# A change to a kernel

A Trainium2 kernel in raw Bass. Each change is traced through the code before it is run; then its result is given, and at the end why.

## The inputs

From the reference program:

~~~python
kernel_name = 'mk_vit_tower_cls_d4_tok_img768_r4_22caa5'
~~~

The reference program's inputs, by name, type and shape:

~~~text
x: float32 [64, 3, 84, 84]
cls_tok: float32 [1, 1, 192]
L0_tok_conv_w: float32 [192, 3, 16, 16]
L0_tok_conv_b: float32 [192]
L0_tok_pos_table: float32 [1024, 192]
L0_attn_qA: float32 [192, 48]
L0_attn_qB: float32 [48, 192]
L0_attn_kA: float32 [192, 48]
L0_attn_kB: float32 [48, 192]
L0_attn_vA: float32 [192, 48]
L0_attn_vB: float32 [48, 192]
L0_attn_o_w: float32 [192, 192]
L0_ffn_gate_w: float32 [192, 32]
L0_ffn_gate_b: float32 [32]
L0_ffn_w1: float32 [32, 192, 768]
L0_ffn_b1: float32 [32, 768]
L0_ffn_w2: float32 [32, 768, 192]
L0_ffn_b2: float32 [32, 192]
L1_attn_qkv_w: float32 [2304, 192]
L1_attn_proj_w: float32 [192, 768]
L1_attn_proj_b: float32 [192]
L1_attn_tab_kv: float32 [30, 64]
L1_attn_tab_kh: float32 [30, 64]
L1_attn_tab_vv: float32 [30, 64]
L1_attn_tab_vh: float32 [30, 64]
L1_ffn_Wg: float32 [192, 8]
L1_ffn_W1: float32 [8, 192, 768]
L1_ffn_b1: float32 [8, 768]
L1_ffn_W2: float32 [8, 768, 192]
L1_ffn_b2: float32 [8, 192]
L2_attn_qkv_w: float32 [576, 192]
L2_attn_proj_w: float32 [192, 192]
L2_attn_proj_b: float32 [192]
L2_attn_rand_matrix: float32 [12, 16, 32]
L2_ffn_ln1_g: float32 [192]
L2_ffn_ln1_b: float32 [192]
L2_ffn_in_w: float32 [576, 192]
L2_ffn_in_b: float32 [576]
L2_ffn_out_w: float32 [192, 192]
L2_ffn_out_b: float32 [192]
L2_ffn_mlp_w1: float32 [192, 768]
L2_ffn_mlp_b1: float32 [768]
L2_ffn_mlp_w2: float32 [768, 192]
L2_ffn_mlp_b2: float32 [192]
L2_ffn_ln2_g: float32 [192]
L2_ffn_ln2_b: float32 [192]
L2_ffn_gate_w: float32 [4, 192]
L2_ffn_gate_b: float32 [4]
L2_ffn_exp_w1: float32 [4, 192, 768]
L2_ffn_exp_b1: float32 [4, 768]
L2_ffn_exp_w2: float32 [4, 768, 192]
L2_ffn_exp_b2: float32 [4, 192]
L3_attn_Wq: float32 [192, 192]
L3_attn_bq: float32 [192]
L3_attn_Wk: float32 [192, 192]
L3_attn_bk: float32 [192]
L3_attn_Wv: float32 [192, 192]
L3_attn_bv: float32 [192]
L3_attn_Wo: float32 [192, 192]
L3_attn_bo: float32 [192]
L3_ffn_g1: float32 [192]
L3_ffn_b1: float32 [192]
L3_ffn_g2: float32 [192]
L3_ffn_b2: float32 [192]
L3_ffn_Wr: float32 [192]
L3_ffn_br: float32 []
L3_ffn_Wq: float32 [192, 192]
L3_ffn_bq: float32 [192]
L3_ffn_Wk: float32 [192, 192]
L3_ffn_bk: float32 [192]
L3_ffn_Wv: float32 [192, 192]
L3_ffn_bv: float32 [192]
L3_ffn_Wo: float32 [192, 192]
L3_ffn_bo: float32 [192]
L3_ffn_Wm: float32 [192, 192]
L3_ffn_bm: float32 [192]
L3_ffn_W1: float32 [192, 768]
L3_ffn_bf1: float32 [768]
L3_ffn_W2: float32 [768, 192]
L3_ffn_bf2: float32 [192]
~~~

## The kernel

This version passes the check below. Parts that the changes do not touch are left out, as marked.

~~~python
import numpy as np
import concourse.bass as bass
from concourse import mybir
from contextlib import ExitStack
F32 = mybir.dt.float32
F32R = mybir.dt.float32r
I32 = mybir.dt.int32
ALU = mybir.AluOpType
ACT = mybir.ActivationFunctionType
AX = mybir.AxisListType
D = 192
DA = 128
DB = D - DA
IMG, SLOT = 64, 26
SIDE = 5
TOK = IMG * SLOT
TILES = TOK // 128
# ... lines 18 to 28 left out
        self.sem, self.at = sem, at
class Attention:
    def __init__(self, dram, kind, H, d, G, qk, qcol, vcol, C, dve_steps, scale=1.0, bias=None, vb=None, ob=None,
                 no=2, R=96, NC=2, low_rank=False, mix=False):
        self.dram, self.kind, self.H, self.d, self.G = dram, kind, H, d, G
        self.qk, self.qcol, self.vcol, self.C, self.dve_steps = qk, qcol, vcol, C, dve_steps
        self.scale, self.bias, self.vb, self.ob, self.no = scale, bias, vb, ob, no
        self.no_q = 4 if kind == "performer" else NC
        self.R, self.NC, self.HCH, self.low_rank, self.mix = R, NC, H // NC, low_rank, mix
class Columns:
    def __init__(self, spec):
        self.at, self.n = {}, 0
# ... lines 41 to 48 left out
SHAPE_COLS = Columns([("ident", 128), ("head16", 6), ("head32", 3), ("head64", 2), ("cos", SLOT), ("sin", SLOT),
# ... lines 50 to 61 left out
def vit_tower(nc, a, out, stop=99):
# ... lines 63 to 65 left out
    def pb(name):
        return ctx.enter_context(nc.psum_tensor(name, [128, 512], F32))
    signals = {}
    def signal(name, start=START):
        signals[name] = Signal(ctx.enter_context(nc.semaphore(name)), start)
        return signals[name]
    with ctx:
        h_tok = sb("h_tok", [128, TILES, D])
        y_tok = sb("y_tok", [128, TILES, D])
        n_tok = sb("n_tok", [128, TILES, D])
# ... lines 76 to 92 left out
        AW, NARROW, MIXED_END = 5760, 2304, 3584
# ... lines 94 to 118 left out
        at = ExitStack()
        wp_hi = sb("wp_hi", [128, AW], F32R, at)
        wp_lo = sb("wp_lo", [128, AW], F32R, at)
        xs = sb("xs", [128, 3, 2, 128], F32R, at)
# ... lines 123 to 125 left out
        wp_raw = sb("wp_raw", [128, AW], scope=rw)
        low = sb("low", [48, 3 * 256 + 5 * D], scope=rw)
        rw.close()
        q_t = sb("q_t", [128, 4 * 424], scope=at)
        k_t = sb("k_t", [128, 4, 416], scope=at)
        k_x = sb("k_x", [128, 12 * 416], scope=at)
        v_x = sb("v_x", [128, 2 * 1536 + 128], scope=at)
        z_t = [sb(f"z_t{j}", [128, 12, SLOT], scope=at) for j in range(2)]
        p_t = [sb(f"p_t{j}", [128, 12, 32], scope=at) for j in range(2)]
# ... lines 135 to 140 left out
        rel_a = sb("rel_a", [128, 12, 32], scope=at)
        at.close()
        bank = [pb(f"bank{j}") for j in range(8)]
# ... lines 144 to 152 left out
        phases = []
        def base(**adds):
            b = {k: signals[k].at for k in adds}
            for k, v in adds.items():
                signals[k].at += v
            return b
# ... lines 159 to 180 left out
        def conv_phase():
            b = base(job_full=TILES, job_used=TILES)
            def tensor(pe):
                pe.wait_ge(s["conv_in"].sem, 32)
                PC = PIX // 128
                def product(t, c):
                    nc.tensor.matmul(bank[t % 8][:, 0:D], pix[:, c, 128 * t:128 * t + 128], conv_w[:, c, :],
                                     start=c == 0, stop=False)
                def bias(t):
                    nc.tensor.matmul(bank[t % 8][:, 0:D], conv_row[0:1, 128 * t:128 * t + 128],
                                     conv_row[0:1, TOK:TOK + D], start=False, stop=True)\
                        .then_inc(s["job_full"].sem, 1)
                for c in range(PC):
                    pe.wait_ge(pix_in[c], 16)
                    for t in range(8):
                        product(t, c)
                for t in range(8):
                    bias(t)
                for t in range(8, TILES):
                    pe.wait_ge(s["job_used"].sem, b["job_used"] + t - 7)
                    for c in range(PC):
                        product(t, c)
                    bias(t)
            def vector(dve):
                dve.wait_ge(s["consts_in"].sem, 16 * CONSTS)
                for t in range(TILES):
                    dve.wait_ge(s["job_full"].sem, b["job_full"] + t + 1)
                    nc.vector.tensor_tensor(h_tok[:, t, :], bank[t % 8][:, 0:D], tok0[:, t, :],
                                            ALU.add).then_inc(s["job_used"].sem, 1)
            phases.append(dict(tensor=tensor, vector=vector))
        def norm_phase(src, dst, *others):
            b = base(dve_step=2 * TILES + 2, act_step=1, scale_full=1)
            ON_DVE = 7
            def vector(dve):
                for t in range(TILES):
                    nc.vector.bn_stats(stats[:, t, :], src[:, t, :]).then_inc(s["dve_step"].sem, 1)
                for t in range(TILES):
                    dve.wait_ge(s["dve_step"].sem, b["dve_step"] + t + 1)
                    nc.vector.bn_aggr(mv[:, t, :], stats[:, t, :]).then_inc(s["dve_step"].sem, 1)
                dve.wait_ge(s["dve_step"].sem, b["dve_step"] + 2 * TILES)
                nc.vector.tensor_scalar(rstd[:, 0, :], mv[:, :, 1], LN_EPS, None,
                                        ALU.add).then_inc(s["dve_step"].sem, 1)
                dve.wait_ge(s["act_step"].sem, b["act_step"] + 1)
                nc.vector.reciprocal(rstd[:, 2, :], rstd[:, 1, :]).then_inc(s["dve_step"].sem, 1)
                dve.wait_ge(s["dve_step"].sem, b["dve_step"] + 2 * TILES + 2)
                nc.vector.scalar_tensor_tensor(rstd[:, 3, :], mv[:, :, 0], -1.0, rstd[:, 2, :], ALU.mult,
                                               ALU.mult).then_inc(s["scale_full"].sem, 1)
                for t in range(ON_DVE):
                    nc.vector.tensor_scalar(dst[:, t, :], src[:, t, :], mv[:, t, 0:1], rstd[:, 2, t:t + 1],
                                            ALU.subtract, ALU.mult)
            def scalar(act):
                preload(ACT.Sqrt)
                act.wait_ge(s["dve_step"].sem, b["dve_step"] + 2 * TILES + 1)
                nc.scalar.activation(rstd[:, 1, :], rstd[:, 0, :], ACT.Sqrt).then_inc(s["act_step"].sem, 1)
                act.wait_ge(s["scale_full"].sem, b["scale_full"] + 1)
                for t in range(ON_DVE, TILES):
                    nc.scalar.activation(dst[:, t, :], src[:, t, :], ACT.Identity, bias=rstd[:, 3, t:t + 1],
                                         scale=rstd[:, 2, t:t + 1])
            phases.append(beside(dict(vector=vector, scalar=scalar), *others))
        def transpose_b(o, x):
            ident = shp[:, SHAPE_COLS["ident"]]
# ... lines 242 to 254 stand in the diff
                    for j in range(n):
                        y = src[:, t0 + j, :]
                        nc.tensor.transpose(pa[:, 128 * j:128 * j + 128], y[:, 0:DA], ident)
                        ins = transpose_b(pbk[:, 128 * j:128 * j + 128], y)
                    ins.then_inc(s["t_full"].sem, 1)
            def scalar(act):
                def root(i):
                    t0, n = TBLK[i]
                    act.wait_ge(s["dve_step"].sem, b["dve_step"] + 2 * (t0 + n) + i + 1)
                    nc.scalar.activation(rstd[:, 1, t0:t0 + n], rstd[:, 0, t0:t0 + n], ACT.Sqrt)\
                        .then_inc(s["root"].sem, 1)
                def normalise(i):
                    t0, n = TBLK[i]
                    act.wait_ge(s["scale_full"].sem, b["scale_full"] + i + 1)
                    for t in range(t0, t0 + n):
                        ins = nc.scalar.activation(src[:, t, :], norm_of[:, t, :], ACT.Identity,
                                                   bias=rstd[:, 3, t:t + 1], scale=rstd[:, 2, t:t + 1])
                    ins.then_inc(s["normed"].sem, 1)
                def high(i):
                    t0, n = TBLK[i]
                    act.wait_ge(s["t_full"].sem, b["t_full"] + i + 1)
                    for part in range(2):
                        src_p = banks(i, n)[part]
                        c = slice(128 * t0, 128 * (t0 + n))
                        for o in ((feat[:, part, c],) if ln else ((xa_hi, xb)[part][:, c],)):
                            if ln:
                                g = DATA_COLS.lo(ln) + part
                                ins = nc.scalar.activation(o, src_p, ACT.Identity, bias=dat[:, g + 2:g + 3],
                                                           scale=dat[:, g:g + 1])
                            else:
                                ins = nc.scalar.activation(o, src_p, ACT.Identity)
                    ins.then_inc(s["hi_full"].sem, 1)
                if norm_of is not None:
                    preload(ACT.Sqrt)
                    root(0)
# ... lines 290 to 295 stand in the diff
                    normalise(2)
                    normalise(3)
                else:
                    high(0)
                for i in range(1, 4):
                    high(i)
            def vector(dve):
                def statistics(i):
                    t0, n = TBLK[i]
                    first = b["dve_step"] + 2 * t0 + i
                    for t in range(t0, t0 + n):
                        nc.vector.bn_stats(stats[:, t, :], norm_of[:, t, :]).then_inc(s["dve_step"].sem, 1)
# ... lines 308 to 331 left out
                for i, (t0, n) in enumerate(TBLK):
# ... lines 333 to 341 left out
                    nc.vector.tensor_tensor(xb[64:128, c], vb, xb[64:128, c].bitcast(F32), ALU.subtract)\
                        .then_inc(s["lo_full"].sem, 1)
# ... lines 344 to 347 left out
        def five(o, wh, wl, xh, xl, xbt, w_first, start=True, stop=True):
            parts = [(wh[0], xh), (wh[0], xl), (wl[0], xh), (wh[1], xbt), (wl[1], xbt)]
# ... lines 350 to 353 left out
        def gates(E, g_col, gb_col, kind):
# ... lines 355 to 360 left out
            def logits(pe):
                pe.wait_ge(s["dve_step"].sem, b["dve_step"] + 2)
                NJ = TOK // 4
                for j in range(4):
                    c = slice(NJ * j, NJ * (j + 1))
                    five(bank[j][0:E, 0:NJ], [gw_hi[:, 0, 0:E], gw_hi[:, 1, 0:E]],
                         [gw_lo[:, 0, 0:E], gw_lo[:, 1, 0:E]], xa_hi[:, c], xa_lo[:, c], xb[:, c], True)\
                        .then_inc(s["job_full"].sem, 1)
                pe.wait_ge(s["job_used"].sem, b["job_used"] + 4)
# ... lines 370 to 377 left out
                ins.then_inc(s["job_full"].sem, 1)
            def turn(pe):
                pe.wait_ge(s["job_full"].sem, b["job_full"] + 6)
# ... lines 381 to 386 left out
            def exponents(act):
                NJ = TOK // 4
                for j in range(4):
                    act.wait_ge(s["job_full"].sem, b["job_full"] + j + 1)
                    nc.scalar.activation(gate_t[0:E, NJ * j:NJ * (j + 1)], bank[j][0:E, 0:NJ], ACT.Identity)\
                        .then_inc(s["job_used"].sem, 1)
# ... lines 393 to 397 left out
            def keep_turned(act):
                for t in range(TILES):
                    act.wait_ge(s["t_full"].sem, b["t_full"] + t + 1)
                    nc.scalar.activation(gate_t[0:E, 128 * t:128 * t + 128], bank[1 + t % 3][0:E, 0:128],
                                         ACT.Identity).then_inc(s["t_used"].sem, 1)
            def vector(dve):
# ... lines 404 to 408 left out
                dve.wait_ge(s["job_full"].sem, b["job_full"] + 5)
# ... lines 410 to 412 left out
                def first_of(eq_src, target, dst):
                    order = shp[:, SHAPE_COLS["order8"]][:, 0:E].unsqueeze(1).to_broadcast(n3)
# ... lines 415 to 453 left out
                dve.sem_inc(s["job_full"].sem, 1)
            return dict(tensor=(logits, turn), scalar=(exponents, keep_turned), vector=vector)
        def expert_weights(E, dram, after):
            b = base(w_split=4 * E, w_in0=16 * ((E + 1) // 2), w_in1=16 * (E // 2))
            def sync(sp):
                sp.wait_ge(s[after[0]].sem, after[1])
                for e in range(min(E, 2)):
                    sp.dma_start(raw[e][:, :], dram[e]).then_inc((s["w_in0"], s["w_in1"])[e].sem, 16)
            def gpsimd(pool):
                split_weights(pool, b, 0, 0, 0)
            return dict(sync=sync), dict(gpsimd=gpsimd), b
        def split_weights(pool, b, e, j, i, before_low=None):
# ... lines 466 to 475 left out
            nc.gpsimd.tensor_tensor(w1_lo[j][:, :, :], r1, w1_hi[j][:, :, :].bitcast(F32),
                                    ALU.subtract).then_inc(s["w_split"].sem, 1)
            pool.wait_ge(s["w_split"].sem, b["w_split"] + 4 * e + 2)
            nc.gpsimd.tensor_tensor(w2[j][:, :, D:2 * D], r2, w2[j][:, :, 0:D].bitcast(F32),
                                    ALU.subtract).then_inc(s["w_split"].sem, 1)
        def experts_phase(E, dram, b1_col, b2_col, res, func, weights, gating=None):
# ... lines 482 to 495 left out
            def sync(sp):
                if E > 2:
                    with sp.Fori(0, E // 2 - 1) as i:
                        for j in range(2):
                            sp.wait_ge(s["w_split"].sem, b["w_split"] + 4 * (2 * i + j + 1))
                            sp.dma_start(raw[j][:, :], dram[bass.ds(2 * i + j + 2, 1)]
                                         .rearrange("o p n -> p (o n)")).then_inc(w_in[j].sem, 16)
            def gpsimd(pool):
                def next_weights(e, j, i):
                    pool.wait_ge(s["h_split"].sem, b["h_split"] + 24 * e + 12)
                    def before_low():
                        pool.wait_ge(s["h_split"].sem, b["h_split"] + 24 * e + 24)
                        hold(pool)
                    split_weights(pool, b, e + 1, j, i, before_low)
                if E > 1:
                    next_weights(0, 1, 0)
                    with pool.Fori(0, E // 2 - 1) as i:
                        for j in range(2):
                            next_weights(2 * i + 1 + j, j, i + 1)
# ... lines 515 to 584 left out
            def vector(dve):
# ... lines 586 to 592 left out
                def split(e, j, k):
# ... lines 594 to 599 left out
                    for m in range(HC):
# ... lines 601 to 606 left out
                        nc.vector.tensor_tensor(hid_lo[k % 2][:, m, 0:w], h,
                                                hid_hi[k % 2][:, m, 0:w].bitcast(F32),
                                                ALU.subtract).then_inc(s["h_split"].sem, 1)
# ... lines 610 to 632 left out
        def quantise_phase(x):
# ... lines 634 to 637 left out
            def tensor(pe):
                pe.wait_ge(s["dve_step"].sem, b["dve_step"] + 1)
                nc.tensor.transpose(bank[0][0:1, 0:128], top, shp[:, SHAPE_COLS["ident"]])\
                    .then_inc(s["t_full"].sem, 1)
                pe.wait_ge(s["dve_step"].sem, b["dve_step"] + 4)
                nc.tensor.matmul(bank[1][:, 0:1], row[0:1, ROW_COLS["ones"]], one[0:1, :], start=True, stop=True)\
                    .then_inc(s["job_full"].sem, 1)
            def vector(dve):
                link = chain(dve, s["dve_step"], [b["dve_step"]])
                link(nc.vector.tensor_reduce(top, v, AX.X, ALU.max, apply_absolute_value=True))
                dve.wait_ge(s["t_full"].sem, b["t_full"] + 1)
                link(nc.vector.tensor_reduce(one[0:1, :], bank[0][0:1, 0:128], AX.X, ALU.max))
                link(nc.vector.tensor_scalar(one[0:1, :], one[0:1, :], 1.0 / 127.0, None, ALU.mult))
                link(nc.vector.tensor_scalar(one[0:1, :], one[0:1, :], 1e-8, None, ALU.max))
                dve.wait_ge(s["job_full"].sem, b["job_full"] + 1)
                link(nc.vector.tensor_copy(sc, bank[1][:, 0:1]))
                link(nc.vector.reciprocal(inv, sc))
                magic = 1.5 * 2.0 ** 23
                link(nc.vector.tensor_scalar(q, v, inv, magic, ALU.mult, ALU.add))
                link(nc.vector.tensor_scalar(q, q, magic, 127.0, ALU.subtract, ALU.min))
                link(nc.vector.tensor_scalar(q, q, -128.0, sc, ALU.max, ALU.mult))
                link(nc.vector.tensor_tensor(q, q, v, ALU.subtract))
                nc.vector.tensor_tensor(v, v, q, ALU.add)
            phases.append(dict(tensor=tensor, vector=vector))
        def route_phase():
# ... lines 663 to 674 left out
            def sync(sp):
                sp.wait_ge(s["phase_done"].sem, 3 * ROUTE[0])
                sp.dma_start(k_x[0:IMG, 1800:1800 + SLOT * SLOT], a["earlier"]).then_inc(s["bridge"].sem, 16)
                sp.wait_ge(s["job_used"].sem, b["job_used"] + 4)
                sp.dma_start(turn_d[0:1, :], s_row).then_inc(s["bridge"].sem, 16)
                sp.wait_ge(s["bridge"].sem, b["bridge"] + 32)
                sp.dma_start(s26, by_image(0)).then_inc(s["bridge"].sem, 16)
                sp.wait_ge(s["dve_step"].sem, b["dve_step"] + 9)
                sp.dma_start(by_image(1), w26).then_inc(s["bridge"].sem, 16)
                sp.dma_start(by_image(2), m26).then_inc(s["bridge"].sem, 16)
                sp.wait_ge(s["bridge"].sem, b["bridge"] + 80)
                sp.dma_start(w_row, turn_d[1:2, :]).then_inc(s["bridge"].sem, 16)
                sp.dma_start(m_row, turn_d[2:3, :]).then_inc(s["bridge"].sem, 16)
            def tensor(pe):
                pe.wait_ge(s["dve_step"].sem, b["dve_step"] + 2)
                for j in range(4):
                    c = slice(NJ * j, NJ * (j + 1))
                    five(bank[j][0:2, 0:NJ], [gw_hi[:, 0, 0:2], gw_hi[:, 1, 0:2]],
                         [gw_lo[:, 0, 0:2], gw_lo[:, 1, 0:2]], xa_hi[:, c], xa_lo[:, c], xb[:, c], True)\
                        .then_inc(s["job_full"].sem, 1)
                pe.wait_ge(s["bridge"].sem, b["bridge"] + 112)
                for x in range(12):
                    r, j = BROADCAST[x]
                    pe.wait_ge(s["job_used"].sem, b["job_used"] + (4 if x < 4 else x + 1))
                    src = (w_row, s_row, m_row)[r]
                    nc.tensor.matmul(bank[4 + x % 4][:, 0:NJ], row[0:1, ROW_COLS["ones"]],
                                     src[:, NJ * j:NJ * (j + 1)], start=True, stop=True).then_inc(s["job_full"].sem, 1)
            def scalar(act):
                for j in range(4):
                    act.wait_ge(s["job_full"].sem, b["job_full"] + j + 1)
                    nc.scalar.activation(s_row[:, NJ * j:NJ * (j + 1)], bank[j][0:1, 0:NJ], ACT.Sigmoid,
                                         bias=row[0:1, ROW_COLS.lo("L3_br"):ROW_COLS.lo("L3_br") + 1])\
                        .then_inc(s["job_used"].sem, 1)
            def vector(dve):
# ... lines 709 to 731 left out
                for x in range(12):
                    r, j = BROADCAST[x]
                    dve.wait_ge(s["job_full"].sem, b["job_full"] + 4 + x + 1)
# ... lines 735 to 737 left out
                    if r == 0:
                        nc.vector.tensor_tensor(o_f[:, 0:NJ], feat[:, 0, c], p, ALU.mult)
                        link(nc.vector.tensor_tensor(o_f[:, NJ:2 * NJ], feat[:, 1, c], p, ALU.mult))
                        nc.vector.tensor_reduce(pool[:, :, mc], o_f[:, 0:2 * NJ].rearrange(
                            "p (c m t) -> p c m t", c=2, t=SLOT), AX.X, ALU.add).then_inc(s["job_used"].sem, 1)
                        dve.wait_ge(s["job_used"].sem, b["job_used"] + 4 + x + 1)
                        link(nc.vector.memset(sml[:, 140:141], 0.0))
                    elif r == 1:
# ... lines 746 to 750 left out
                        t.then_inc(s["job_used"].sem, 1)
                        dve.wait_ge(s["job_used"].sem, b["job_used"] + 4 + x + 1)
                        link(nc.vector.tensor_tensor(feat[:, :, c], feat[:, :, c], o_f[:, 0:2 * NJ].rearrange(
                            "p (c n) -> p c n", c=2), ALU.add))
                    else:
                        nc.vector.tensor_copy(mask_b[:, c], p)
                        nc.vector.tensor_copy(mask_row[:, c], p[0:1, :])
                        nc.vector.tensor_scalar(o_f[:, 0:NJ], p, -1.0, 1.0, ALU.mult, ALU.add)\
                            .then_inc(s["job_used"].sem, 1)
                        dve.wait_ge(s["job_used"].sem, b["job_used"] + 4 + x + 1)
# ... lines 761 to 764 left out
                    dve.sem_inc(s["dve_step"].sem, 1)
            BROADCAST = [(0, j) for j in range(4)] + [(r, j) for j in range(4) for r in (1, 2)]
            phases.append(dict(tensor=tensor, scalar=scalar, vector=vector, sync=sync))
        mask_b = spare_low[:, 0:TOK]
        mask_row = wp_hi[0:1, MIXED_END:MIXED_END + TOK]
        bias_hi, bias_lo = (wp_hi[0:1, MIXED_END + TOK + D * j:MIXED_END + TOK + D * j + D] for j in range(2))
        ROUTE = [0]
        def add_phase(dst, src):
            def vector(dve):
                nc.vector.tensor_tensor(dst[:, :, :], dst[:, :, :], src[:, :, :], ALU.add)
            phases.append(dict(vector=vector))
# ... lines 776 to 829 stand in the diff
            QW = n + 8
            W = H * d
            halves = 2 if W > 512 else 1
            HH, WH = H // halves, W // halves
            qk = cfg.qk
            qk_order = sorted(range(len(qk)), key=lambda y: qk[y][0][0] != "k")
            rel_kind = cfg.kind == "rel"
            kq = {"causal": [("qk", 0, 1)], "performer": [("fk", 0, 1)]}.get(cfg.kind, [("k", 0, 1), ("q", 0, 1)])
            if G == 4:
                order = [("qk", 0, 1)] if cfg.kind == "performer" else []
                order += [("exp", 2, 0), ("bd", 1, 0), ("values", 0, 0), ("v", 2, 0), ("scores", 3, 0)] + kq
                order += [("exp", 3, 0), ("bd", 2, 0), ("values", 1, 0), ("v", 3, 0)]
                order += [("fq", 0, 1)] if cfg.kind == "performer" else []
                order += [("out", 0, -1), ("scores", 0, 1), ("bd", 3, 0), ("exp", 0, 1), ("values", 2, 0), ("v", 0, 1),
                          ("back", 0, -1), ("scores", 1, 1), ("bd", 0, 1), ("exp", 1, 1), ("values", 3, 0),
                          ("v", 1, 1), ("back", 1, -1), ("scores", 2, 1)]
                dve_order = [("normalise", 1, 0), ("split", 0, -1), ("shift", 3, 0), ("normalise", 2, 0),
# ... lines 847 to 857 stand in the diff
            half = len(qk) // 2
            projected = {"qk": qk_order, "k": qk_order[:half], "q": qk_order[half:]}
            jobs = []
            for name, i, g in turns(order):
                if name in projected:
                    jobs += [("qk", i, y) for y in projected[name]]
                elif name in ("fq", "fk"):
                    jobs += [(name, i, c) for c in range(4)]
                elif name == "v":
                    jobs += [("v", G * i + g, v) for v in range(halves)]
                elif name == "scores" and rel_kind:
                    jobs.append(("rel", G * i + g, 0))
                elif name == "mass":
                    jobs.append(("mass", G * i + g, 0))
                elif name == "out":
# ... lines 873 to 880 left out
            NA, NB = len(av_banks), len(back_banks)
            C = cfg.dve_steps
# ... lines 883 to 913 left out
            def gpsimd(pool):
                nc.gpsimd.memset(n_tok[:, :, :], 0.0).then_inc(s["bd_zero"].sem, 1)
                if rel_kind:
                    nc.gpsimd.memset(rel_table, 0.0).then_inc(s["rel_table"].sem, 1)
                    pool.wait_ge(s["rel_table"].sem, b["rel_table"] + 1)
                    for k in range(4):
                        nc.gpsimd.tensor_copy(rel_table[32 * k:32 * k + 20, 64 * k:64 * k + 64],
                                              dat[32 * k:32 * k + 20, DATA_COLS["tabv"]])\
                            .then_inc(s["rel_table"].sem, 1)
                    pool.wait_ge(s["rel_table"].sem, b["rel_table"] + 5)
                def stage(t):
                    if t > 1:
                        pool.wait_ge(s["job_full"].sem, b["job_full"] + at["v", t - 2, halves - 1] + 1)
                    for p, x in enumerate((xa_hi, xa_lo, xb)):
                        o = xs[:, p, t % 2, :].rearrange("p (m s) -> p m s", s=32)[:, :, 0:SLOT]
                        nc.gpsimd.tensor_copy(o, x[:, 104 * t:104 * t + 104].rearrange("p (m s) -> p m s", s=SLOT))\
                            .then_inc(s["staged"].sem, 1)
                def blocks(t):
                    pool.wait_ge(s["staged"].sem, b["staged"] + 3 * min(t + 2, 16))
                    pool.wait_ge(s["px_full"].sem, b["px_full"] + t + 1)
                    if t > 1:
                        pool.wait_ge(s["av_full"].sem, b["av_full"] + halves * (t - 1))
                    for im in (2, 3):
                        r = slice(32 * im, 32 * im + 32)
                        nc.gpsimd.tensor_copy(p_bd[t % 2][r, :, SLOT * im:SLOT * im + SLOT],
                                              p_x[t % 2][r, 0:H, 0:SLOT]).then_inc(s["bd_low"].sem, 1)
                        pool.wait_ge(s["bd_low"].sem, b["bd_low"] + 2 * t + im - 1)
                stage(0)
                stage(1)
                pool.wait_ge(s["bd_zero"].sem, b["bd_zero"] + 1)
                for t in range(16):
                    blocks(t)
                    if t < 14:
                        stage(t + 2)
            ready = s["att_ready"].at
            def tensor(pe):
                pe.wait_ge(s["att_ready"].sem, ready)
                def job(*name):
                    pe.wait_ge(s["job_used"].sem, b["job_used"] + at[name] - 1)
                    return bank_of(at[name])
                def used(*name):
                    pe.wait_ge(s["job_used"].sem, b["job_used"] + at[name] + 1)
                def scores(i, g):
# ... lines 957 to 971 left out
                def rel_scores(i, g):
# ... lines 973 to 979 left out
                    ins.then_inc(s["job_full"].sem, 1)
                def mass(t):
# ... lines 982 to 987 left out
                    ins.then_inc(s["job_full"].sem, 1)
                def values(t, g):
# ... lines 990 to 995 left out
                    for v in range(halves):
# ... lines 997 to 1015 left out
                        ins.then_inc(s["av_full"].sem, 1)
                def projections(i, ys):
                    m = slice(n * i, n * i + n)
                    for y in ys:
                        o = job("qk", i, y)
                        c0 = cfg.qcol(y)
                        hold(pe)
                        five(o[0:R, 0:n], w_pair(wp_hi, c0, R), w_pair(wp_lo, c0, R), xa_hi[:, m], xa_lo[:, m],
                             xb[:, m], True).then_inc(s["job_full"].sem, 1)
                def features(i, f):
                    first = 0 if f == "fq" else 2
                    pe.wait_ge(s["qk_ready"].sem, b["qk_ready"] + 2 * i + (1 if f == "fk" else 2))
                    for c in range(4):
# ... lines 1029 to 1034 left out
                        nc.tensor.matmul(o, shp[0:96, h0:h0 + 96], squares[:, q0:q0 + n],
                                         start=False, stop=True).then_inc(s["job_full"].sem, 1)
                def value_projection(t):
                    pe.wait_ge(s["staged"].sem, b["staged"] + 3 * (t + 1))
                    for v in range(halves):
                        o = job("v", t, v)[:, 0:WH]
                        c0 = cfg.vcol + WH * v
                        five(o, w_pair(wp_hi, c0, WH), w_pair(wp_lo, c0, WH), xs[:, 0, t % 2, :], xs[:, 1, t % 2, :],
                             xs[:, 2, t % 2, :], False).then_inc(s["job_full"].sem, 1)
                def project_out(i):
                    pe.wait_ge(s["o_split"].sem, b["o_split"] + i + 1)
                    for k in range(2):
                        o = job("out", i, k)[:, 0:n]
                        c0 = 64 * k
# ... lines 1049 to 1064 left out
                        ins.then_inc(s["job_full"].sem, 1)
# ... lines 1066 to 1093 left out
            def scalar(act):
                act.wait_ge(s["att_ready"].sem, ready)
                act.wait_ge(s["bd_zero"].sem, b["bd_zero"] + 1)
                def job(*name):
                    act.wait_ge(s["job_full"].sem, b["job_full"] + at[name] + 1)
                    return bank_of(at[name])
                def projections(i, ys):
                    if cfg.kind != "performer":
                        act.wait_ge(s["k_done"].sem, b["k_done"] + i)
                    for y in ys:
# ... lines 1104 to 1108 left out
                            ins.then_inc(s["job_used"].sem, 1)
                            continue
                        dst = {"q": q_t[0:R, qcols(c)], "k": k_chunk(c), "qr": q_turned[:, n * (c % 2):n * (c % 2) + n],
# ... lines 1112 to 1117 left out
                        ins.then_inc(s["job_used"].sem, 1)
                    if cfg.kind == "performer":
                        act.wait_ge(s["job_used"].sem, b["job_used"] + at["qk", i, qk_order[-1]] + 1)
# ... lines 1121 to 1124 left out
                def features(i, f):
                    if f == "fk":
                        act.wait_ge(s["k_done"].sem, b["k_done"] + i)
                    for c in range(4):
                        dst = q_t[0:96, qcols(c)] if f == "fq" else k_chunk(c)
                        nc.scalar.activation(dst, job(f, i, c)[0:96, 0:n], ACT.Exp)\
                            .then_inc(s["job_used"].sem, 1)
# ... lines 1132 to 1136 left out
                            act.wait_ge(s["av_full"].sem, b["av_full"] + halves * (t - 1))
# ... lines 1138 to 1148 left out
                        ins.then_inc(s["job_used"].sem, 1)
# ... lines 1150 to 1152 left out
                        act.wait_ge(s["av_full"].sem, b["av_full"] + halves * (t - 1))
# ... lines 1154 to 1158 left out
                def mass(t, g):
                    nc.scalar.activation(rel_mass[g], job("mass", t, 0)[:, 0:384], ACT.Identity)\
                        .then_inc(s["job_used"].sem, 1)
# ... lines 1162 to 1164 left out
                        .then_inc(s["job_used"].sem, 1)
# ... lines 1166 to 1170 left out
                def values(i, g):
# ... lines 1172 to 1176 left out
                    for v in range(halves):
                        act.wait_ge(s["av_full"].sem, b["av_full"] + halves * t + v + 1)
                        src = bank[av_banks[(halves * t + v) % NA]][:, 0:104 * m].rearrange("p (c n) -> p c n", c=m)
                        dst = o4[:, v * m:v * m + m, g, :]
# ... lines 1181 to 1188 left out
                def project_out(i):
                    for k in range(2):
                        o = job("out", i, k)[:, 0:n]
                        dst = feat[:, k, n * i:n * i + n]
# ... lines 1193 to 1197 left out
                        ins.then_inc(s["job_used"].sem, 1)
# ... lines 1199 to 1218 left out
            def vector(dve):
                dve.wait_ge(s["att_ready"].sem, ready)
# ... lines 1221 to 1227 left out
                def spread(i):
                    if cfg.kind == "causal":
                        dve.wait_ge(s["job_used"].sem, b["job_used"] + at["qk", i, qk_order[-1]] + 1)
# ... lines 1231 to 1239 left out
                    for c in range(NC):
                        last = ("fk", i, c) if cfg.kind == "performer" else ("qk", i, qk.index(("k", c)))
                        dve.wait_ge(s["job_used"].sem, b["job_used"] + at[last] + 1)
# ... lines 1243 to 1252 left out
                def shift(t, g):
# ... lines 1254 to 1263 left out
                    if cfg.kind == "log2":
                        link(nc.vector.tensor_reduce(mx, sc, AX.X, ALU.max))
                        link(nc.vector.tensor_scalar(mx, mx, LOG2E, None, ALU.mult))
                        nc.vector.scalar_tensor_tensor(z, sc, LOG2E, bc(mx.unsqueeze(2), n3), ALU.mult,
                                                       ALU.subtract).then_inc(s["s_used"].sem, 1)
# ... lines 1269 to 1284 left out
                    src = sc
                    if cfg.kind == "causal":
# ... lines 1287 to 1289 left out
                        src = z
                    if cfg.kind == "rel":
                        dve.wait_ge(s["job_used"].sem, b["job_used"] + at["rel", t, 0] + 1)
# ... lines 1293 to 1318 left out
                        src = z
# ... lines 1320 to 1322 left out
                def normalise(t, g):
# ... lines 1324 to 1335 left out
                    if cfg.kind == "rel":
                        if t:
                            dve.wait_ge(s["job_full"].sem, b["job_full"] + at["mass", t - 1, 0] + 1)
# ... lines 1339 to 1360 left out
                def split_result(i):
                    o_f = result(i)
                    if i:
                        dve.wait_ge(s["job_used"].sem, b["job_used"] + at["out", i - 1, 1] + 1)
# ... lines 1365 to 1399 left out
                assert done[0] == b["it_dve"] + C * NI, (cfg.dram, (done[0] - b["it_dve"]) / NI)
            for name, uses in (("s_used", cfg.kind != "softmax"), ("z_full", cfg.kind in ("softmax", "rel", "causal")),
                               ("p_full", cfg.kind != "performer"),
                               ("qk_ready", cfg.kind == "performer")):
                if not uses:
                    signals[name].at = b[name]
            phases.append(beside(dict(tensor=tensor, scalar=scalar, vector=vector, gpsimd=gpsimd), *others))
        qk4 = [("q", 0), ("q", 1), ("k", 0), ("k", 1)]
        std = dict(H=12, d=16, G=4, qk=qk4, qcol=lambda x: 96 * x, vcol=2 * D, C=3 * D)
        l0 = Attention("L0_att", "causal", 6, 32, 4, [(k, c) for k in ("q", "qr", "k", "kr") for c in range(2)],
                    lambda x: 96 * x, 4 * D, 5 * D, 25, scale=32 ** -0.5, low_rank=True)
        l1 = Attention("L1_att", "rel", 12, 64, 2, [(k, c) for k in ("q", "k") for c in range(6)],
                    lambda x: 128 * x, 12 * 128, 18 * 128, 65, scale=0.125, ob="L1_ob", no=6, R=128, NC=6)
        l2a = Attention("L2_att", "performer", dve_steps=17, ob="L2a_ob", NC=4, **std)
        l2f = Attention("L2_fat", "softmax", dve_steps=17, scale=0.25, bias="L2f", vb="L2f_vb", ob="L2f_ob", **std)
        l3a = Attention("L3_att", "log2", dve_steps=41, bias="L3a", vb="L3a_vb", ob="L3a_ob", **std)
        l3f = Attention("L3_fat", "softmax", dve_steps=19, scale=0.25, bias="L3f", vb="L3f_vb", ob="L3f_ob", mix=True,
                     **std)
# ... lines 1418 to 1438 stand in the diff
        features_phase(y_tok, split)
        experts_phase(1, a["L2_mlp"], "L2m_b1", "L2m_b2", y_tok, ACT.Gelu, w)
        load, split, w = expert_weights(4, a["L2_exp"], ("phase_done", 3 * len(phases)))
        features_phase(n_tok, load, split, ln="ln_L2f2", norm_of=y_tok)
# ... lines 1443 to 1449 stand in the diff
        norm_phase(h_tok, y_tok)
# ... lines 1451 to 1457 stand in the diff
        experts_phase(1, a["L3_mlp"], "L3_b1", "L3_b2", y_tok, ACT.Gelu, w)
        add_phase(h_tok, y_tok)
        block = ctx.enter_context(nc.Block())
        loads = [(shp[:, :], a["shape_pack"]), (dat[:, :], a["data_pack"]), (row[:, :], a["row_pack"]),
                 (tok0[:, :, :], a["tok0"])]
        CONSTS = len(loads)
        started = [n for n in names if signals[n] and n not in
                   ("consts_in", "conv_in", "w_in0", "w_in1", "att_in", "out_done", "bridge", "phase_done", "holds")]
        def run(eng, kind):
            for n, ph in enumerate(phases):
                if kind in ph:
                    ph[kind](eng)
                if kind != "gpsimd":
                    eng.drain().then_inc(s["phase_done"].sem, 1)
                eng.wait_ge(s["phase_done"].sem, 3 * (n + 1))
        @block.sync
        def _(sp):
            for dst, src in ((conv_w[:, :, :], a["conv_w"]), (conv_row[:, :], a["conv_row"])):
                sp.dma_start(dst, src).then_inc(s["conv_in"].sem, 16)
            for c in range(PIX // 128):
                sp.dma_start(pix[:, c, :], a["pixels"][:, c, :]).then_inc(pix_in[c], 16)
            for dst, src in loads:
                sp.dma_start(dst, src).then_inc(s["consts_in"].sem, 16)
# ... lines 1481 to 1483 left out
            sp.wait_ge(s["phase_done"].sem, 3 * len(phases))
            sp.dma_start(out, h_tok[:, :, :]).then_inc(s["out_done"].sem, 16)
            sp.wait_ge(s["out_done"].sem, 16)
        @block.gpsimd
        def _(pool):
            for n in started:
                pool.sem_inc(signals[n].sem, START)
# ... lines 1491 to 1534 left out
def expert_pack(w1, w2):
    E = w1.shape[0]
# ... lines 1537 to 1658 left out
~~~

## The check

Each version is built for the chip and then run in the instruction-level simulator with its race detector on. The run must end, and the outputs must be finite and agree with the reference within bounds. A version can fail by a data race, a semaphore race, a deadlock, NaN or inf, wrong values, a read of memory that it has not written, or a refusal by the build. The simulator fills memory that was never written with NaN and refuses most reads of bytes that still belong to an earlier tile.

## Change 1, to the kernel above

~~~diff
--- before.py
+++ after.py
@@ -242,13 +242,17 @@
             nc.tensor.transpose(o, x[:, DB:D], ident)
             return nc.tensor.transpose(o[0:DB, :], x[:, DA:D], ident)
         TBLK = [(0, 2), (2, 4), (6, 4), (10, 3)]
-        def features_phase(src, *others, ln=None, norm_of=None):
+        def features_phase(src, *others, ln=None, norm_of=None, products=None):
             b = base(t_full=4, t_used=4, dve_step=2 * TILES + 4, root=4, normed=4, hi_full=4, scale_full=4, lo_full=4, hi_step=8 if ln else 0)
             ident = shp[:, SHAPE_COLS["ident"]]
             def banks(i, n):
                 return bank[2 * i][:, 0:128 * n], bank[2 * i + 1][:, 0:128 * n]
             def tensor(pe):
+                if products:
+                    products["tensor"](pe)
                 for i, (t0, n) in enumerate(TBLK):
+                    if products and i in (1, 2):
+                        products["kept"](pe, 1 if i == 1 else 5)
                     if norm_of is not None:
                         pe.wait_ge(s["normed"].sem, b["normed"] + i + 1)
                     pa, pbk = banks(i, n)
@@ -290,6 +294,8 @@
                     root(1)
                     normalise(0)
                     root(2)
+                    if products:
+                        products["scalar"](act)
                     normalise(1)
                     root(3)
                     high(0)
@@ -776,54 +782,74 @@
         def attention_weights(cfg, after):
             cols = 2 * cfg.C + (cfg.no + (2 if cfg.mix else 0)) * D
             low_rank = cfg.low_rank
-            b = base(att_in=32 if low_rank else 16, att_hi=1, att_ready=1, pool_step=1, lo_full=0, job_full=10 if low_rank else 0,
-                     job_used=10 if low_rank else 0)
+            ON_POOL, ON_ACT = (cols, cols) if cols <= NARROW else (cols // 3, cols * 2 // 3)
+            shared = ON_POOL < cols
+            b = base(att_in=32 if low_rank or shared else 16, att_hi=2 * shared, att_ready=1 + shared,
+                     pool_step=2, job_full=5 * low_rank, job_used=5 * low_rank)
             n, QW = 4 * cfg.G * SLOT, 4 * cfg.G * SLOT + 8
-            pads = [xs[:, p, :, :].rearrange("p j (m s) -> p (j m) s", s=32)[:, :, SLOT:32] for p in range(3)] + [p[:, :, SLOT:32] for p in p_t] + [v_x[:, :]]
-            pads += [q_t[:, 0:cfg.no_q * QW].rearrange("p (c n) -> p c n", n=QW)[:, :, n:QW], rel_a[:, :, 20:32]]
+            pads = [xs[:, p, :, :].rearrange("p j (m s) -> p (j m) s", s=32)[:, :, SLOT:32] for p in range(3)]
+            pads += [p[:, :, SLOT:32] for p in p_t] + [v_x[:, :], rel_a[:, :, 20:32]]
+            q_pads = q_t[:, 0:cfg.no_q * QW].rearrange("p (c n) -> p c n", n=QW)[:, :, n:QW]
+            def high(c0, c1):
+                return wp_hi[:, c0:c1], wp_raw[:, c0:c1]
+            def low_part(c0, c1):
+                return wp_lo[:, c0:c1], wp_raw[:, c0:c1], wp_hi[:, c0:c1].bitcast(F32), ALU.subtract
             def sync(sp):
-                sp.wait_ge(s["phase_done"].sem, 3 * after)
+                if after:
+                    sp.wait_ge(s["phase_done"].sem, 3 * after)
                 if low_rank:
                     sp.dma_start(low[:, :], a[cfg.dram + "_low"]).then_inc(s["att_in"].sem, 16)
                     sp.dma_start(wp_raw[:, 2 * cfg.C:cols], a[cfg.dram]).then_inc(s["att_in"].sem, 16)
+                elif shared:
+                    sp.dma_start(wp_raw[:, 0:ON_POOL], a[cfg.dram][:, 0:ON_POOL]).then_inc(s["att_in"].sem, 16)
+                    sp.wait_ge(s["att_in"].sem, b["att_in"] + 16)
+                    sp.dma_start(wp_raw[:, ON_POOL:cols], a[cfg.dram][:, ON_POOL:cols])\
+                        .then_inc(s["att_in"].sem, 16)
                 else:
                     sp.dma_start(wp_raw[:, 0:cols], a[cfg.dram]).then_inc(s["att_in"].sem, 16)
-            def tensor(pe):
-                if not low_rank:
-                    return
+            def products(pe):
                 pe.wait_ge(s["att_in"].sem, b["att_in"] + 32)
-                pe.wait_ge(s["lo_full"].sem, b["lo_full"] + 4)
                 for m in range(5):
                     f = (0, 0, 1, 1, 2)[m]
                     for k in range(2):
-                        n = 2 * m + k
-                        if n >= 4:
-                            pe.wait_ge(s["job_used"].sem, b["job_used"] + n - 3)
-                        nc.tensor.matmul(bank[n % 4][:, 0:D], low[:, 256 * f + 128 * k:256 * f + 128 * k + 128],
-                                         low[:, 768 + D * m:768 + D * m + D], start=True, stop=True)\
-                            .then_inc(s["job_full"].sem, 1)
+                        ins = nc.tensor.matmul(bank[3 + m][:, D * k:D * k + D],
+                                               low[:, 256 * f + 128 * k:256 * f + 128 * k + 128],
+                                               low[:, 768 + D * m:768 + D * m + D], start=True, stop=True)
+                    ins.then_inc(s["job_full"].sem, 1)
+            def products_kept(pe, m):
+                pe.wait_ge(s["job_used"].sem, b["job_used"] + m)
+            def keep_products(act):
+                for m in range(5):
+                    act.wait_ge(s["job_full"].sem, b["job_full"] + m + 1)
+                    dst = wp_raw[:, 0:2 * cfg.C].rearrange("p (k c) -> p k c", k=2)[:, :, D * m:D * m + D]
+                    nc.scalar.activation(dst, bank[3 + m][:, 0:2 * D].rearrange("p (k c) -> p k c", k=2),
+                                         ACT.Identity).then_inc(s["job_used"].sem, 1)
             def scalar(act):
-                for m in range(5 if low_rank else 0):
-                    for k in range(2):
-                        n = 2 * m + k
-                        act.wait_ge(s["job_full"].sem, b["job_full"] + n + 1)
-                        c = k * cfg.C + D * m
-                        nc.scalar.activation(wp_raw[:, c:c + D], bank[n % 4][:, 0:D], ACT.Identity)\
-                            .then_inc(s["job_used"].sem, 1)
-                act.wait_ge(s["att_in"].sem, b["att_in"] + (32 if low_rank else 16))
+                act.wait_ge(s["att_in"].sem, b["att_in"] + 32)
+                for c0, c1 in ((ON_ACT, cols), (ON_POOL, ON_ACT)):
+                    nc.scalar.activation(*high(c0, c1), ACT.Identity).then_inc(s["att_hi"].sem, 1)
+            def vector(dve):
+                dve.wait_ge(s["att_hi"].sem, b["att_hi"] + 1)
+                nc.vector.tensor_tensor(*low_part(ON_ACT, cols)).then_inc(s["att_ready"].sem, 1)
+            def gpsimd(pool):
+                for m in pads:
+                    nc.gpsimd.memset(m.bitcast(F32) if m.dtype == F32R else m, 0.0)
+                pool.wait_ge(s["att_in"].sem, b["att_in"] + (32 if low_rank else 16))
                 if low_rank:
-                    act.wait_ge(s["job_used"].sem, b["job_used"] + 10)
-                nc.scalar.activation(wp_hi[:, 0:cols], wp_raw[:, 0:cols], ACT.Identity)\
-                    .then_inc(s["att_hi"].sem, 1)
-            def gpsimd(pool):
-                for m in pads[:-2] + pads[-1:]:
-                    nc.gpsimd.memset(m.bitcast(F32) if m.dtype == F32R else m, 0.0)
-                pool.wait_ge(s["att_hi"].sem, b["att_hi"] + 1)
-                nc.gpsimd.tensor_tensor(wp_lo[:, 0:cols], wp_raw[:, 0:cols], wp_hi[:, 0:cols].bitcast(F32),
-                                        ALU.subtract).then_inc(s["pool_step"].sem, 1)
+                    pool.wait_ge(s["job_used"].sem, b["job_used"] + 5)
+                nc.gpsimd.tensor_copy(*high(0, ON_POOL)).then_inc(s["pool_step"].sem, 1)
                 pool.wait_ge(s["pool_step"].sem, b["pool_step"] + 1)
-                nc.gpsimd.memset(pads[-2], 0.0).then_inc(s["att_ready"].sem, 1)
-            return dict(sync=sync, tensor=tensor, scalar=scalar, gpsimd=gpsimd)
+                ins = nc.gpsimd.tensor_tensor(*low_part(0, ON_POOL))
+                if shared:
+                    pool.wait_ge(s["att_hi"].sem, b["att_hi"] + 2)
+                    ins = nc.gpsimd.tensor_tensor(*low_part(ON_POOL, ON_ACT))
+                ins.then_inc(s["pool_step"].sem, 1)
+                pool.wait_ge(s["pool_step"].sem, b["pool_step"] + 2)
+                nc.gpsimd.memset(q_pads, 0.0).then_inc(s["att_ready"].sem, 1)
+            parts = dict(sync=sync, gpsimd=gpsimd)
+            if shared:
+                parts.update(scalar=scalar, vector=vector)
+            return parts, dict(tensor=products, scalar=keep_products, kept=products_kept)
         def attention(cfg, res, *others):
             G, R, NC, HCH, H, d, no = cfg.G, cfg.R, cfg.NC, cfg.HCH, cfg.H, cfg.d, cfg.no
             NI, n = IMG // (4 * G), 4 * G * SLOT
@@ -847,11 +873,11 @@
                              ("spread", 0, 1), ("normalise", 3, 0), ("shift", 0, 1), ("normalise", 0, 1),
                              ("back", 0, -1), ("shift", 1, 1), ("back", 1, -1), ("shift", 2, 1)]
             else:
-                order = [("k", 0, 1), ("bd", 0, 0), ("mass", 0, 0), ("q", 0, 1), ("scores", 0, 1), ("values", 0, 0),
-                         ("v", 0, 1), ("out", 0, -1), ("bd", 1, 0), ("mass", 1, 0), ("exp", 0, 1), ("scores", 1, 1),
-                         ("values", 1, 0), ("v", 1, 1), ("back", 0, -1), ("exp", 1, 1)]
-                dve_order = [("normalise", 0, 0), ("split", 0, -1), ("spread", 0, 1), ("normalise", 1, 0),
-                             ("shift", 0, 1), ("shift", 1, 1), ("back", 0, -1)]
+                order = [("values", 0, 0), ("k", 0, 1), ("bd", 1, 0), ("q", 0, 1), ("v", 0, 1), ("mass", 1, 0),
+                         ("scores", 0, 1), ("values", 1, 0), ("exp", 0, 1), ("v", 1, 1), ("out", 0, -1), ("bd", 0, 1),
+                         ("mass", 0, 1), ("scores", 1, 1), ("exp", 1, 1), ("back", 0, -1)]
+                dve_order = [("normalise", 1, 0), ("split", 0, -1), ("spread", 0, 1), ("shift", 0, 1),
+                             ("normalise", 0, 1), ("back", 0, -1), ("shift", 1, 1)]
             def turns(steps):
                 return [(name, i + ahead, g) for i in range(-1, NI + 1) for name, g, ahead in steps
                         if 0 <= i + ahead < NI]
@@ -1418,21 +1444,22 @@
         def scores_done():
             return "s_full", signals["s_full"].at + 16
         conv_phase()
-        features_phase(n_tok, attention_weights(l0, 1), norm_of=h_tok)
+        weights, products = attention_weights(l0, 0)
+        features_phase(n_tok, weights, norm_of=h_tok, products=products)
         load, split, w = expert_weights(32, a["L0_exp"], scores_done())
         attention(l0, h_tok, load)
         features_phase(n_tok, split, norm_of=h_tok)
         g = gates(32, "L0_g", "L0_gb", "softmax")
         experts_phase(32, a["L0_exp"], "L0_b1", "L0_b2", h_tok, ACT.Gelu, w, g)
-        features_phase(n_tok, attention_weights(l1, len(phases)), norm_of=h_tok)
-        load, split, w = expert_weights(8, a["L1_exp"], ("av_full", signals["av_full"].at + 2 * 14))
+        features_phase(n_tok, attention_weights(l1, len(phases))[0], norm_of=h_tok)
+        load, split, w = expert_weights(8, a["L1_exp"], ("av_full", signals["av_full"].at + 2 * 15))
         attention(l1, h_tok, load)
         features_phase(n_tok, split, norm_of=h_tok)
         g = gates(8, "L1_g", None, "top1")
         experts_phase(8, a["L1_exp"], "L1_b1", "L1_b2", h_tok, ACT.Silu, w, g)
-        features_phase(n_tok, attention_weights(l2a, len(phases)), norm_of=h_tok)
+        features_phase(n_tok, attention_weights(l2a, len(phases))[0], norm_of=h_tok)
         attention(l2a, h_tok)
-        norm_phase(h_tok, y_tok, attention_weights(l2f, len(phases)))
+        norm_phase(h_tok, y_tok, attention_weights(l2f, len(phases))[0])
         features_phase(n_tok, ln="ln_L2f1", norm_of=y_tok)
         load, split, w = expert_weights(1, a["L2_mlp"], scores_done())
         attention(l2f, y_tok, load)
@@ -1443,7 +1470,7 @@
         g = gates(4, "L2_g", "L2_gb", "top2")
         experts_phase(4, a["L2_exp"], "L2e_b1", "L2e_b2", y_tok, ACT.Gelu, w, g)
         add_phase(h_tok, y_tok)
-        norm_phase(h_tok, n_tok, attention_weights(l3a, len(phases)))
+        norm_phase(h_tok, n_tok, attention_weights(l3a, len(phases))[0])
         quantise_phase(n_tok)
         features_phase(n_tok)
         attention(l3a, h_tok)
@@ -1451,7 +1478,7 @@
         features_phase(n_tok, ln="ln_L3f1", norm_of=y_tok)
         ROUTE[0] = len(phases)
         route_phase()
-        phases.append(attention_weights(l3f, len(phases)))
+        phases.append(attention_weights(l3f, len(phases))[0])
         load, split, w = expert_weights(1, a["L3_mlp"], scores_done())
         attention(l3f, y_tok, load)
         features_phase(n_tok, split, ln="ln_L3f2", norm_of=y_tok)
~~~

### Trace

1. Hunks in diff order.
- `features_phase` gains `products`. PE calls `products["tensor"]` first and `kept` (1, then 5) at blocks 1 and 2. ACT calls `products["scalar"]` after `root(2)`.
- `attention_weights`: counts for att_in, att_hi, att_ready, pool_step, job_full and job_used change. `ON_POOL`/`ON_ACT` split the columns of wp_raw, wp_hi and wp_lo. Low-rank products move to banks 3..7. The l0 load may start with `after` = 0, and a pair of dicts is returned.
- The G = 2 `order` and `dve_order` are rewritten (l1 only).
- Call sites take `[0]`; l0 passes `products`; the L1_exp gate goes from 2 * 14 to 2 * 15.

2. Do the widths agree? l0: C = 960, cols = 1920 + 384 = 2304 = NARROW, so not shared. l2a, l2f and l3a: 1152 + 384 = 1536. l3f: 1152 + 768 = 1920. l1: C = 2304, cols = 4608 + 1152 = 5760 = AW, so shared with ON_POOL = 1920 and ON_ACT = 3840. The three ranges tile 0..5760.

3. Products and banks. Features block i uses banks 2i and 2i+1; product m uses bank 3+m. Block 0 (banks 0, 1) is disjoint. Block 1 (2, 3) is preceded by `products["kept"](pe, 1 ...)`, so bank 3 has been copied out. Block 2 (4, 5) waits for 5, covering banks 4..7 and so block 3 too. Conv used all eight banks, but every compute engine waits on phase_done before this phase. Two products fill 384 of 512 columns. The second `start=True` clears bits, not data, by the Trainium skill's PSUM page, and neither product accumulates again, so the first half stays intact.

4. Does ACT evacuate correctly? Job m waits `b["job_full"] + m + 1`, incremented by the second matmul of the pair; matmuls complete in order. The destination is column k*960 + 192m, as in the old copy. Columns 1920..2304 come from the DMA. Pool waits att_in + 32 and job_used + 5, so wp_raw is complete before `tensor_copy(*high(0, ON_POOL))`.

5. Cycle in the features phase? PE products need only att_in. ACT reaches `keep_products` after root(0..2) and normalise(0), which need DVE statistics. PE block 0 needs normalise(0), earlier on ACT. Block 1 needs keep 0 and normalise(1), and normalise(1) follows the keeps. `high(0)` comes later still. The DVE interleave is partly left out, but the new ACT work waits on nothing from it. No cycle follows.

6. Shared load for l1. DMA 2 is issued only after `sp.wait_ge(... b["att_in"] + 16)`, so Pool's wait at +16 can be met only by DMA 1. ACT waits 32. att_hi = 1 means 3840..5760 is rounded, which DVE reads; att_hi = 2 means 1920..3840, which Pool reads. att_ready takes one from DVE and one from Pool; `ready` is the total of 2, so both must arrive. In unshared cases it takes Pool's single increment.

7. Pool's first low subtract has no increment when shared. Does `memset(q_pads)` race it? For l1 q_pads reach column 6*216 = 1296 of the area that wp_raw reuses. The memset waits for pool_step + 2, set by the second subtract. By the GPSIMD page each Q7 core runs its own 16 partitions in turn, and all three instructions use the same partitions per core. DVE and ACT read at columns from 1920 up, beyond 1296. Closed.

8. Operand legality: Pool touches only SBUF; the F32R outputs and bitcast inputs match `split_weights`. DVE subtracts SBUF tensors. ACT reads PSUM and writes SBUF. `beside` is left out; it must merge a vector part, and the features phase already holds a vector function.

9. `after` = 0 for l0: the DMAs may write `low` and wp_raw[1920:2304] while conv runs. Could pix, conv_w, conv_row or tok0 lie there? Their allocations are left out, so no overlap can be shown or excluded. No printed phase-0 line names `low` or wp_raw. Pool pads begin only after phase_done 3. This stays a residual risk.

10. l1 order, NI = 8, PE/ACT. i = -1: k0, q0, v t0, scores t0, exp t0, v t1, bd t0, mass t0, scores t1, exp t1. DVE: spread 0, shift t0, normalise t0, shift t1. bd t0 follows exp t0 and needs normalise t0, which precedes shift t1. Closed.

11. i = 0: values t0, k1, bd t1, q1, v t2, mass t1, scores t2, values t1, exp t2, v t3, bd t2, mass t2, scores t3, exp t3. DVE: normalise t1, spread 1, shift t2, normalise t2, shift t3. normalise t1 waits mass t0 (already issued); normalise t2 waits mass t1, ahead of scores t2 on PE. k1 follows scores t1, so k_x is free for spread 1. v t2 and v t3 follow values t0 and t1.

12. Pool for l1: stages 0 and 1, blocks 0, stage 2 (needs v t0), blocks 1 (needs normalise t1), stage 3 (needs v t1). v t2 wants staged 9, which is stage 2; v t3 wants 12, which is stage 3. blocks 2 wants av_full 2, from values t0. All predecessors are earlier. The job ring needs jobs up to at-2 used: v t3 half 0 needs mass t1 used, half 1 needs rel t2 used, and ACT takes both before it waits in exp t2.

13. A middle trip, i = 3: DVE normalise t7, split 2, spread 4, shift t8, normalise t8, back 2, shift t9. split 2 needs out 1, consumed in trip 2. PE ends with out 2, mass t8, scores t9, back 2. Does DVE `back` 2 ahead of shift t9 close a cycle with PE, which issues scores t9 first? scores t9 can need at most shift t8's bank release if scores use one bank. exp t9 blocks ACT only, and out 2 is already done there. A cycle would need back_banks to share a score bank still waiting on shift t9. The bank table and those waits are left out; no printed line shows that sharing.

14. Last trips. i = 7: values t14, bd t15, mass t15, values t15, out 6, back 6. i = 8: split 7, out 7, back 7. Counts per kind are unchanged, so the C = 65 assertion holds by count.

15. L1_exp gate: values t13 now precedes scores t15, so +28 would be too early. +30 needs values t14, at i = 7, after v t15 and scores t15. This restores the old guarantee.

16. l3f is appended as a phase without scalar work. Pool may run past phase_done, but the three compute engines wait att_ready before attention. mask_row starts at column 3584, above 1920.

17. Weighing: counts, banks and the reordered chain close on the printed lines. The riskiest new access is the product matmuls sharing banks 3..7 with the transposes, closed by `products["kept"](pe, 1 if i == 1 else 5)`. The open points are the early l0 DMA against conv buffers (a race) and the back/shift order (a deadlock). The forecast is that the check passes.

Verdict before the run: it passes the check (chance of passing: 75 in 100).

### Result

The version passed the check. It also gave the right result on a Trainium2 chip.

## Why change 1 passed

A near version read memory that it had not written, or went out of bounds:

~~~text
RuntimeError: Attempt to read data for sbuf tensor q_t (id: 54) accessed memory that's potentially conflicting with
  - raw0 (line 65, 
~~~

From that version to this one:

~~~diff
--- before.py
+++ after.py
@@ -1453,5 +1453,5 @@
         experts_phase(32, a["L0_exp"], "L0_b1", "L0_b2", h_tok, ACT.Gelu, w, g)
         features_phase(n_tok, attention_weights(l1, len(phases))[0], norm_of=h_tok)
-        load, split, w = expert_weights(8, a["L1_exp"], ("av_full", signals["av_full"].at + 2 * 14))
+        load, split, w = expert_weights(8, a["L1_exp"], ("av_full", signals["av_full"].at + 2 * 15))
         attention(l1, h_tok, load)
         features_phase(n_tok, split, norm_of=h_tok)
~~~

The easiest place to break was the early expert load in `attention(l1, h_tok, load)`. Its DMAs write `raw`, and the near version's message shows that `raw0` shares bytes with `q_t`.

For l1, `W = H * d` is 768, so `halves` is 2 and each `values` step adds 2 to `av_full`. Tile t is `G * i + g`, with `G` 2 and `NI` 8.

In the old order `("scores", 1, 1)` came before `("values", 1, 0)`. A gate of +28, values t0 to t13, therefore fell after scores t15 at i = 6. The new order puts `("values", 1, 0)` before `("scores", 1, 1)`. At i = 6, +28 is reached while scores t15 is still ahead on PE.

`signals["av_full"].at + 2 * 15` needs values t14, which PE issues at i = 7, after scores t15. The Trainium skill's TensorE page says that matmuls start and complete in program order, so that count means the score matmuls are done.

The near version differs only in `2 * 14`. Its message names a read of `q_t` against `raw0`. The reader is likely the score matmul of t15 and the writer the load into `raw[0]`. The message prints neither instruction. The rule on conflicting bytes comes from the message, the count from the code. The chip run also gave the right result.

The trace in hindsight. The forecast was right. Step 15 decided it: values t13 now precedes scores t15, so +28 is too early, and +30 needs values t14 at i = 7. The near version's failure confirms this.

Step 9 rested on left-out allocations: whether the l0 load at `after` = 0 overlaps the conv buffers. Step 13 rested on the left-out bank table and waits for `back`. Steps 8 and 12 leaned in part on left-out lines, `beside` and the ACT use of the rel job. The pass shows no race from the early load and no deadlock in the checked run, and the chip result agrees for the run made there.

To carry over. When a change reorders software-pipelined steps, recount every semaphore threshold outside the loop that stands for "the last reader is done", here the `av_full` gate on a DMA into bytes shared with `q_t`.
